# A change to a kernel

A Trainium2 kernel in raw Bass. Each change is traced through the code before it is run; then its result is given, and at the end why.

## The inputs

From the reference program:

~~~python
kernel_name = 'mk_decoder_preln_d1_seqx_r4_f0c4bc'
~~~

The reference program's inputs, by name, type and shape:

~~~text
x: float32 [16, 256, 512]
ctx_2048: float32 [16, 256, 512]
L0_attn_wq: float32 [512, 512]
L0_attn_wk: float32 [512, 128]
L0_attn_wv: float32 [512, 128]
L0_attn_wo: float32 [512, 512]
L0_xattn_theta_w: float32 [128, 256]
L0_xattn_theta_b: float32 [128]
L0_xattn_phi_w: float32 [128, 256]
L0_xattn_phi_b: float32 [128]
L0_xattn_g_w: float32 [128, 256]
L0_xattn_g_b: float32 [128]
L0_xattn_ln_gamma: float32 [128, 512]
L0_xattn_ln_beta: float32 [128, 512]
L0_xattn_out_w: float32 [256, 128]
L0_xattn_out_b: float32 [256]
L0_ffn_Wg: float32 [512, 8]
L0_ffn_w1: float32 [8, 512, 2048]
L0_ffn_w2: float32 [8, 2048, 512]
~~~

## The kernel

This version passes the check below. Parts that the changes do not touch are left out, as marked.

~~~python
from contextlib import ExitStack
import concourse.bass as bass
from concourse import mybir
F32 = mybir.dt.float32
F32R = mybir.dt.float32r
BF16 = mybir.dt.bfloat16
I32 = mybir.dt.int32
ALU = mybir.AluOpType
ACT = mybir.ActivationFunctionType
AX = mybir.AxisListType
P = 128
B, S, D = 16, 256, 512
NT = B * S // P
TPB = S // P
KD = D // P
H, G, HD = 32, 8, 16
REP = H // G
# ... lines 18 to 26 left out
ST = SLOTS // P
EPS = 1e-5
MASKED = -1e30
ONE = 1
CH = 4
def wait(eng, sem, value):
    if not (isinstance(value, int) and value <= 0):
        eng.wait_ge(sem, ONE + value)
def wait_apart(eng, sem, value, passed, start=ONE):
    if not (isinstance(value, int) and value <= 0):
        eng.wait_ge(sem, start + value).then_inc(passed, 1)
def f32(ap):
    return ap.bitcast(F32)
class Scope:
# ... lines 41 to 52 left out
    def sb(self, name, shape, dt=F32):
        return self.ctx.enter_context(self.nc.sbuf_tensor(name, shape, dt))
    def ps(self, name, shape, dt=F32):
        return self.ctx.enter_context(self.nc.psum_tensor(name, shape, dt))
    def sem(self, name):
        self.sems.append(self.nc.alloc_semaphore(name))
        return self.sems[-1]
# ... lines 60 to 62 left out
    def credit(self):
        engines = (self.nc.gpsimd, self.nc.scalar, self.nc.vector, self.nc.sync)
        for i, sem in enumerate(self.sems):
            engines[i % len(engines)].sem_inc(sem, ONE)
        self.nc.all_engine_barrier()
def split_passes(eng, out, lhs, rhs, first=True, last=True, **kw):
# ... lines 69 to 71 left out
def stage_constants(nc, io, t):
    with Scope(nc) as s:
        raw = {n: s.sb(f"raw_{n}", list(t[n][0].shape)) for n in t["split"]}
        ident_set, mask_set = s.sem("ident_zeroed"), s.sem("mask_zeroed")
        raw_loaded = {n: s.sem(f"raw_{n}_loaded") for n in t["split"]}
        tables_loaded = s.sem("tables_loaded")
        hi_done, lo_done = s.sem("weights_hi_done"), s.sem("weights_lo_done")
# ... lines 79 to 135 left out
def stage_qkv(nc, io, t):
    with Scope(nc) as s:
# ... lines 138 to 149 left out
        x_loaded = [s.sem(f"x_loaded{c}") for c in range(CH)]
        stats, moments, eps_added, rstd_ready = (s.sem(n) for n in ("stats", "moments", "eps_added", "rstd_ready"))
        xn_ready, xT_ready, xh_ready, xl_ready = (s.sem(n) for n in ("xn_ready", "xT_ready", "xh_ready", "xl_ready"))
        proj_ready, rot_cos, rot_sin, rot_done, v_done = (
            s.sem(n) for n in ("proj_ready", "rot_cos", "rot_sin", "rot_done", "v_done"))
        passed_pool, passed_dve = s.sem("qkv_passed_pool"), s.sem("qkv_passed_dve")
        s.credit()
        block = s.ctx.enter_context(nc.Block())
        steps = NT // CH
# ... lines 159 to 166 left out
        def _(sp):
            def load(j):
                for c in range(CH):
                    n = CH * j + c
                    wait(sp, xn_ready, n - CH + 1)
# ... lines 172 to 175 left out
        def _(pool):
# ... lines 177 to 182 left out
            def first():
                for n in range(2 * CH):
                    rstd_of(n, n % CH)
            def turn(j, split_next, norm_next):
                for c in range(CH):
                    n = CH * j + c
                    pool.wait_ge(rot_sin, ONE + 2 * n + 2)
                    wait_apart(pool, rot_cos, n + 1, passed_pool)
# ... lines 191 to 198 left out
        def _(act):
            def split_hi(n, c):
                act.wait_ge(xT_ready, ONE + n + 1)
                wait(act, proj_ready, n - CH + 1)
                act.activation(xh[c][:].rearrange("p k n -> p (k n)"), xT[c % 2][:], ACT.Copy).then_inc(xh_ready, 1)
            def first():
                for c in range(CH):
                    split_hi(c, c)
            def turn(j, split_next, norm_next):
                for c in range(CH):
                    n = CH * j + c
                    act.wait_ge(rot_sin, ONE + 2 * n + 2)
                    act.activation(t["v"][:, n, :, :],
                                   proj[c % 2][:, D + KVW:QKV].rearrange("p (g d) -> p g d", g=G),
                                   ACT.Copy).then_inc(v_done, 1)
# ... lines 214 to 217 left out
        def _(dve):
            def statistics(j, c):
                n = CH * j + c
                wait(dve, x_loaded[c], 16 * j)
# ... lines 222 to 224 left out
            def normalise(j, c):
                n = CH * j + c
                dve.wait_ge(rstd_ready, ONE + n + 1)
                wait(dve, xT_ready, n - CH + 1)
                dve.tensor_scalar(xn[:, c, :], x[:, c, :], mv[:, c, 0:1], rstd[:, c:c + 1],
                                  ALU.subtract, ALU.mult).then_inc(xn_ready, 1)
            def split_lo(n, c):
                dve.wait_ge(xh_ready, ONE + n + 1)
                dve.tensor_tensor(xl[c][:].rearrange("p k n -> p (k n)"), xT[c % 2][:],
                                  f32(xh[c][:]).rearrange("p k n -> p (k n)"), ALU.subtract).then_inc(xl_ready, 1)
            def first():
                for c in range(CH):
                    statistics(0, c)
                for c in range(CH):
                    normalise(0, c)
                for c in range(CH):
                    split_lo(c, c)
                    statistics(1, c)
                for c in range(CH):
                    normalise(1, c)
            def turn(j, split_next, norm_next):
                for c in range(CH):
                    n = CH * j + c
                    qk = proj[c % 2][:, 0:D + KVW].rearrange("p (h d) -> p h d", d=HD)
                    cs = rc[:, c % 2, :].rearrange("p (h d) -> p h d", d=HD)
                    sn = rs[:, c % 2, :].rearrange("p (h d) -> p h d", d=HD)
                    cos = t["cos"][:, c % TPB, :].unsqueeze(1).to_broadcast([P, H + G, HD])
                    dve.wait_ge(proj_ready, ONE + n + 1)
                    wait(dve, rot_done, 2 * (n - 1))
                    dve.tensor_tensor(cs, qk, cos, ALU.mult).then_inc(rot_cos, 1)
                    for half in range(2):
                        a, b = half * HD // 2, (1 - half) * HD // 2
                        sin = t["sin"][:, c % TPB, a:a + HD // 2].unsqueeze(1).to_broadcast([P, H + G, HD // 2])
                        dve.tensor_tensor(sn[:, :, a:a + HD // 2], qk[:, :, b:b + HD // 2], sin,
                                          ALU.mult).then_inc(rot_sin, 1)
# ... lines 260 to 267 left out
            turns(dve, first, turn)
        @block.tensor
        def _(pe):
            def transposes(n, c):
                pe.wait_ge(xn_ready, ONE + n + 1)
                wait(pe, xl_ready, n - 1)
# ... lines 274 to 276 left out
            def first():
                for c in range(CH):
                    transposes(c, c)
            def turn(j, split_next, norm_next):
                for c in range(CH):
                    n = CH * j + c
                    pe.wait_ge(xl_ready, ONE + n + 1)
                    wait(pe, v_done, n - 1)
                    for half in range(2):
                        a, b = half * 512, min(QKV, half * 512 + 512)
                        for k in range(KD):
                            m = split_passes(pe, proj[c % 2][:, a:b], (xh[c][:, k, :], xl[c][:, k, :]),
                                             [w[:, k, a:b] for w in t["wqkv"]], k == 0, k == KD - 1)
                    m.then_inc(proj_ready, 1)
                    if split_next:
                        transposes(n + CH, c)
            turns(pe, first, turn)
def stage_attention(nc, io, t):
    HALVES = 2 * B
# ... lines 296 to 303 stand in the diff
        nb = [s.sb(f"at_nb{i}", [P, 2, 2, REP, TPB]) for i in range(2)]
        mT = [s.sb(f"at_mT{i}", [32, P], F32R) for i in range(2)]
        pT = [s.sb(f"at_pT{i}", [P, REP, P]) for i in range(8)]
        vc = [s.sb(f"at_vc{i}", [P, TPB, G, 32]) for i in range(2)]
        raw = [s.sb(f"at_raw{i}", [P, TPB, D]) for i in range(2)]
        den = s.sb("at_den", [P, 64])
        rec = s.sb("at_rec", [P, 64])
        recb = s.sb("at_recb", [P, TPB, D])
# ... lines 312 to 333 stand in the diff
            first()
            for j in range(3):
                for e in range(2):
                    step(j, j // 2, j % 2, e)
            with eng.Fori(0, 5) as i:
                for k in range(2):
                    for e in range(2):
                        step(2 * i + 3 + k, i + 1 + k, 1 - k, e)
            for j in range(13, 19):
                for e in range(2):
# ... lines 344 to 375 stand in the diff
                    sp.dma_start(o_rec.rearrange("j (a b) -> (j a) b", b=64), rec[:]).then_inc(sm["rec_stored"], 16)
                if e == 1 and within(j - 2, 0, B):
                    b = j - 2
# ... lines 379 to 387 stand in the diff
                    for r in range(2):
                        sp.dma_start(f32(qs[i][64 * r + 48:64 * r + 49, :, :, :]).rearrange("p g h n -> p (g h n)"),
                                     f32(mT[i % 2][16 * r:16 * r + 16, :])).then_inc(m_loaded[i], 16)
                if e == 0 and within(j - 3, 0, B):
                    b = j - 3
                    wait_apart(sp, sm["rec_stored"], 16 * b + 16, passed_sp)
                    wait_apart(sp, sm["attn_done"], b, passed_sp)
                    sp.dma_start(recb[:].rearrange("p u n -> p (u n)"),
                                 o_rec.unsqueeze(1).to_broadcast([G, HD, TPB * D])).then_inc(sm["recb_loaded"], 16)
                if within(h - 3, 0, HALVES):
                    i, b, x = 1 - e, j - 2 + e, raw[1 - e]
                    wait_apart(sp, sm["sums_kept"], 2 * (h - 3) + 2, passed_sp)
                    sp.dma_start(o_den[(q + e) % 2, UN * i:UN * i + UN], x[HD:P:32, :, :].rearrange("p u n -> p (u n)"))\
                        .then_inc(raw_moved[i], 16)
                    for u in range(UN):
# ... lines 403 to 411 stand in the diff
                for u in range(UN):
                    wait_apart(pool, sm["probs"], h + u + 1, passed_pool)
                    x = pT[4 * set_slot + u]
                    pool.affine_select(out=x[:], in_=x[:], compare_op=ALU.is_ge, fill=0.0, base=0,
                                       pattern=[[0, REP], [1, P]], channel_multiplier=-1).then_inc(sm["masked"], 1)
            def stack_k(b):
                wait(pool, sm["k_turned"], 2 * b)
                k = t["k"][:, bass.ds(TPB * b, TPB), :].rearrange("p u (g d) -> p u g d", d=HD)
                pool.tensor_copy(kst[:, :, :, 0:HD], k).then_inc(sm["k_hi"], 1)
                pool.tensor_copy(kst[:, :, :, 2 * HD:3 * HD], k).then_inc(sm["k_hi"], 1)
# ... lines 422 to 438 stand in the diff
                        pool.wait_ge(raw_moved[r], ONE + 80 * b + 80)
                    pool.wait_ge(sm["recb_loaded"], ONE + 16 * b + 16)
                    x = t["act"][:, bass.ds(TPB * b, TPB), :]
                    pool.tensor_tensor(x, x, recb[:], ALU.mult).then_inc(sm["attn_done"], 1)
                if e == 0 and within(j + 1, 0, B):
                    stack_k(j + 1)
                if e == 1 and within(j, 0, B):
                    wait_apart(pool, sm["sums"], 3 * (h - 3), passed_pool)
                    pool.tensor_copy(vc[q][:, :, :, 0:HD], t["v"][:, bass.ds(TPB * j, TPB), :, :])\
                        .then_inc(sm["v_ready"], 1)
                if live:
                    mask(PIECES * (h - 2) + 8, (3 * e + 2) % 2)
# ... lines 451 to 470 stand in the diff
                    if within(h - 2, 0, HALVES):
                        for r in range(2):
                            n = 2 * p + r
                            slot = (PIECES * e + n) % 8
                            act.wait_ge(sm["shifted"], ONE + PIECES * (h - 2) + n + 1)
                            if r == 0 and p % 2 == 0:
                                wait(act, sm["sums"], 3 * (h - 2) + p // 2 - 1)
# ... lines 478 to 505 stand in the diff
                    if within(h, 0, HALVES):
                        for r in range(2):
                            n = 2 * p + r
# ... lines 509 to 552 stand in the diff
                    for u in range(TPB):
                        g = UN * (1 - e) + 2 * gh
# ... lines 555 to 570 stand in the diff
                        pe.matmul(banks[r][:, c, :], qs[i][rows, p % 2, n, width - P:width],
                                  ks[i][rows, p % 2, 0:width], start=True, stop=False, skip_group_check=True)
                for r in range(2):
                    pe.matmul(banks[r][:, :, width - P:width], t["identb"][:],
                              t["mask"][:].unsqueeze(1).to_broadcast([P, len(heads), P]), start=False, stop=True,
                              skip_group_check=True).then_inc(sm["scores"], 1)
            def shifted(h, i, p):
                kb, qb = BLOCKS[p // 2]
                for r in range(2):
                    n = 2 * p + r
                    rows = slice(64 * r, 64 * r + 49)
                    wait(pe, sm["probs"], PIECES * h + n - 2)
                    pe.matmul(st[n % 3][:], ks[i][rows, p % 2, kb * P:kb * P + P],
                              qs[i][rows, p % 2, :, qb * P:qb * P + P], start=True, stop=True)\
                        .then_inc(sm["shifted"], 1)
            def values(h, e, k, par):
                if k == 1:
                    pe.wait_ge(sm["probs"], ONE + PIECES * h + 8)
                else:
                    pe.wait_ge(sm["masked"], ONE + 8 * h + (4 if k == 0 else 8))
                if k == 0:
                    wait(pe, sm["sums_kept"], 2 * h)
                if k == 1:
                    pe.wait_ge(sm["sums_kept"], ONE + 2 * h + 1)
                for u in range(UN):
                    m = pe.matmul(pv[32 * u:32 * u + 32, :], vc[par][:, BLOCKS[k][0], UN * e + u, :],
# ... lines 597 to 612 stand in the diff
                for p in range(6):
                    if live_d:
                        shifted(h - 2, i_d, p)
# ... lines 616 to 626 stand in the diff
                        if e == 0:
                            pe.wait_ge(sm["v_ready"], ONE + j)
                        values(h - 2, e, 0, (q - 1) % 2)
                    if p == 5 and live_d:
                        values(h - 2, e, 1, (q - 1) % 2)
            steps(pe, first, step)
def stage_out_proj(nc, io, t):
    with Scope(nc) as s:
        x = s.sb("op_x", [P, CH, D])
        ah = [s.sb(f"op_ah{c}", [P, KD, P], F32R) for c in range(CH)]
        al = [s.sb(f"op_al{c}", [P, KD, P], F32R) for c in range(CH)]
        st6 = s.sb("op_st6", [P, CH, 6])
# ... lines 639 to 641 left out
        wo = [s.sb(f"op_wo_{p}", [P, KD, D], F32R) for p in ("hi", "lo")]
        y = [s.ps(f"op_y{c}", [P, D]) for c in range(CH)]
        x_loaded = [s.sem(f"op_x_loaded{c}") for c in range(CH)]
        wo_loaded = [s.sem(f"op_wo_loaded{k}") for k in range(2)]
        names = ("wo_hi", "wo_lo", "hi", "lo", "y_ready", "x1_done", "stats", "moments", "eps", "rstd_ready",
                 "mean_kept", "passed_pool", "passed_dve")
        sm = {n: s.sem("op_" + n) for n in names}
        s.credit()
        block = s.ctx.enter_context(nc.Block())
        steps = NT // CH
        def turns(eng, first, turn):
            first()
            turn(0, True)
            with eng.Fori(1, steps - 1) as j:
                turn(j, True)
            turn(steps - 1, False)
        @block.sync
        def _(sp):
            def load(j):
                for c in range(CH):
                    n = CH * j + c
                    wait(sp, sm["x1_done"], n - CH + 1)
                    sp.dma_start(x[:, c, :], io["x_tiles"][n]).then_inc(x_loaded[c], 16)
            for k in range(KD):
                wait(sp, sm["wo_lo"], k - 1)
                for c in range(KD):
                    rows = io["wo"][:, c, :].rearrange("(g h d) n -> h g d n", h=REP, d=HD)[k]
                    sp.dma_start(raw[k % 2][32 * c:32 * c + 32, :], rows).then_inc(wo_loaded[k % 2], 16)
            load(0)
            with sp.Fori(1, steps) as j:
                load(j)
        @block.gpsimd
        def _(pool):
            def turn(j):
                for c in range(CH):
# ... lines 677 to 679 left out
                    wait_apart(pool, sm["eps"], n + 1, sm["passed_pool"])
# ... lines 681 to 686 left out
        def _(act):
            def split_hi(n, c):
                wait(act, sm["y_ready"], n - CH + 1)
                act.activation(ah[c][:].rearrange("p k n -> p (k n)"), t["act"][:, n, :], ACT.Copy)\
                    .then_inc(sm["hi"], 1)
            def first():
                for k in range(KD):
                    act.wait_ge(wo_loaded[k % 2], ONE + 64 * (k // 2) + 64)
                    act.activation(wo[0][:, k, :], raw[k % 2][:], ACT.Copy).then_inc(sm["wo_hi"], 1)
                for c in range(CH):
                    split_hi(c, c)
# ... lines 698 to 703 left out
        def _(dve):
            def split_lo(n, c):
                dve.wait_ge(sm["hi"], ONE + n + 1)
                dve.tensor_tensor(al[c][:].rearrange("p k n -> p (k n)"), t["act"][:, n, :],
                                  f32(ah[c][:]).rearrange("p k n -> p (k n)"), ALU.subtract).then_inc(sm["lo"], 1)
            def first():
                for k in range(KD):
                    dve.wait_ge(sm["wo_hi"], ONE + k + 1)
                    dve.tensor_tensor(wo[1][:, k, :], raw[k % 2][:], f32(wo[0][:, k, :]), ALU.subtract)\
                        .then_inc(sm["wo_lo"], 1)
                for c in range(CH):
                    split_lo(c, c)
            def turn(j, ahead):
                for c in range(CH):
# ... lines 718 to 725 left out
                    wait(dve, sm["mean_kept"], n - CH + 1)
# ... lines 727 to 730 left out
        def _(pe):
            def first():
                pe.wait_ge(sm["wo_lo"], ONE + KD)
            def turn(j, ahead):
                for c in range(CH):
                    n = CH * j + c
                    pe.wait_ge(sm["lo"], ONE + n + 1)
                    wait(pe, sm["x1_done"], n - CH + 1)
# ... lines 739 to 743 left out
def stage_cross(nc, io, t):
# ... lines 745 to 747 left out
    with Scope(nc) as s:
# ... lines 749 to 756 left out
        bank = [[s.ps(f"cx_bank{c}_{i}", [P, 512]) for i in range(4)] for c in range(CB)]
# ... lines 758 to 772 left out
        ctx_loaded = [s.sem(f"ctx_loaded{c}") for c in range(CB)]
        stored = [s.sem(f"cx_stored{c}") for c in range(CB)]
# ... lines 775 to 780 left out
        sm = {n: s.sem("cx_" + n) for n in names}
        s.credit()
        block = s.ctx.enter_context(nc.Block())
        steps = B // CB
# ... lines 785 to 796 left out
        def _(sp):
            def load(j):
                for c in chains:
                    wait(sp, sm["ctx_res"], CB * j + c + 1 - CB)
# ... lines 801 to 815 left out
            for c in chains:
                sp.wait_ge(stored[c], ONE + 32 * steps)
        @block.gpsimd
        def _(pool):
            def front(j):
                for c in chains:
                    n = CB * j + c
                    wait_apart(pool, sm["ctx_hi"], n + 1, sm["passed_pool"])
                    pool.tensor_tensor(R1[c][:, 2:4, :], ctx_in[c][:], f32(R1[c][:, 0:2, :]),
                                       ALU.subtract).then_inc(sm["ctx_lo"], 1)
            def middle(j):
                for c in chains:
                    n = CB * j + c
                    wait_apart(pool, stored[c], 32 * j, sm["passed_pool"])
# ... lines 830 to 851 left out
        def _(act):
            def ctx_hi(j):
                for c in chains:
                    n = CB * j + c
                    act.wait_ge(ctx_loaded[c], ONE + 16 * j + 16)
                    wait(act, sm["tx"], n + 1 - CB)
                    act.activation(R1[c][:, 0:2, :], ctx_in[c][:], ACT.Copy).then_inc(sm["ctx_hi"], 1)
            def xin_hi(j, c):
                n = CB * j + c
                act.wait_ge(sm["xin"], ONE + TPB * (n + 1))
                wait(act, sm["tx"], n + 1 - CB)
                act.activation(R1[c][:, 4:6, :], xin[c][:], ACT.Copy).then_inc(sm["xin_hi"], 1)
            def latent_hi(j, name):
                r2, at, bias = r2_of[name], bank_of[name], bias_of[name]
                for c in chains:
# ... lines 867 to 871 left out
                    else:
                        act.activation(R2[c][:, r2, :], bank[c][at][:], ACT.Copy).then_inc(sm[name + "_hi"], 1)
# ... lines 874 to 879 left out
            def middle(j):
# ... lines 881 to 887 left out
                for c in chains:
                    n = CB * j + c
                    for i in range(NTT):
                        act.wait_ge(sm["turned"], ONE + NTT * n + i + 1)
                        act.activation(R1[c][:, i, :], bank[c][i][:], ACT.Copy).then_inc(sm["pT_hi"], 1)
            def tail(j, ahead):
# ... lines 894 to 910 left out
                for c in chains:
                    n = CB * j + c
                    for u in range(TPB):
                        act.wait_ge(sm["x3T"], ONE + TPB * n + u + 1)
                        act.activation(R3[c][:, u, :], bank[c][u][:], ACT.Copy).then_inc(sm["x3_hi"], 1)
                for c in chains:
                    n = CB * j + c
                    act.wait_ge(sm["lgT"], ONE + n + 1)
                    act.activation(lgT[c][:], bank[c][0][0:E, 0:TPB * P].rearrange("e (u n) -> e u n", u=TPB),
                                   ACT.Copy).then_inc(sm["lgT_kept"], 1)
            turns(act, front, middle, tail)
        @block.vector
        def _(dve):
            def norm_input(j, c):
                n = CB * j + c
                for u in range(TPB):
                    dve.tensor_scalar(xin[c][:, u, :], t["act"][:, TPB * n + u, :],
                                      t["mean1"][:, TPB * n + u, :], t["rstd1"][:, TPB * n + u, :],
                                      ALU.subtract, ALU.mult).then_inc(sm["xin"], 1)
# ... lines 930 to 934 left out
            def latent_lo(j, name):
                r2, at, bias = r2_of[name], bank_of[name], bias_of[name]
                for c in chains:
# ... lines 938 to 943 left out
                    else:
                        dve.tensor_tensor(R2[c][:, r2 + 1, :], bank[c][at][:], f32(R2[c][:, r2, :]),
                                          ALU.subtract).then_inc(sm[name + "_lo"], 1)
# ... lines 947 to 953 left out
            def middle(j):
                def maximum(c, i):
                    n = CB * j + c
                    dve.wait_ge(sm["scores"], ONE + NTT * n + i + 1)
# ... lines 958 to 1163 left out
def stage_route(nc, io, t):
    with Scope(nc) as s:
# ... lines 1166 to 1190 left out
        sm = {n: s.sem("rt_" + n) for n in names}
# ... lines 1192 to 1212 left out
        def _(dve):
# ... lines 1214 to 1224 left out
            TT(ex[:], lg[:], tiles(red[:, 0, :]), ALU.subtract).then_inc(sm["exp_in"], 1)
# ... lines 1226 to 1247 left out
            step, a = 1, 0
            while step < NT:
                TT(scan[1 - a][:, step:, :], scan[a][:, step:, :], scan[a][:, :NT - step, :], ALU.add)
                link(dve.tensor_copy(scan[1 - a][:, :step, :], scan[a][:, :step, :]))
                step, a = 2 * step, 1 - a
# ... lines 1253 to 1274 left out
def stage_experts(nc, io, t):
    with Scope(nc) as s:
# ... lines 1277 to 1291 left out
        filled = s.sb("ex_filled", [P, ST])
# ... lines 1293 to 1297 left out
        raw_loaded = [s.sem(f"raw_loaded{r}") for r in range(RW)]
# ... lines 1299 to 1306 left out
        sm = {n: s.sem("ex_" + n) for n in names}
# ... lines 1308 to 1324 left out
        def _(sp):
            def load(e, f):
                wait(sp, sm["w_lo"], 2 * (NF * e + f - RW) + 2 if f >= RW else 2 * NF * e)
# ... lines 1328 to 1338 left out
        def _(pool):
            def gather(n, r, first):
                if not first:
                    wait_apart(pool, sm["x_turned"], n - 1, sm["passed_pool"])
                pool.tensor_copy(gi[r][:], slot_gather[:, bass.ds(n, 1)]).then_inc(sm["idx_col"], 1)
                wait_apart(pool, sm["idx_col"], n + 1, sm["passed_pool"])
# ... lines 1345 to 1354 left out
            for i in range(2, BT):
                pool.tensor_copy(rows_in[:, i:i + 1], slot_gather[:, i:i + 1]).then_inc(sm["idx_col"], 1)
                pool.wait_ge(sm["idx_col"], ONE + i + 1)
                pool.indirect_dma_start(ys[:, i, :], None, io["xn3"][:, :],
                                        bass.IndirectOffsetOnAxis(rows_in[:, i:i + 1], 0)).then_inc(early[i - 2], 16)
            for i in range(BT, BT + 2):
                gather(i, i % 2, False)
            with pool.Fori(0, E) as e:
                for b in range(2):
                    m = 2 * e + b
                    pool.tensor_copy(rows_in[:], slot_gather[:, bass.ds(BT * m, BT)]).then_inc(sm["row_cols"], 1)
                    pool.tensor_copy(rows_out[:], slot_scatter[:, bass.ds(BT * m, BT)]).then_inc(sm["row_cols"], 1)
                    wait_apart(pool, sm["row_cols"], 2 * m + 2, sm["passed_pool"])
# ... lines 1368 to 1373 left out
                    for i in range(BT):
                        wait_apart(pool, sm["rows_done"], BT * (m + 1) + i + 1, sm["passed_pool"])
                        pool.indirect_dma_start(io["out_rows"][:, :],
                                                bass.IndirectOffsetOnAxis(rows_out[:, i:i + 1], 0), ys[:, i, :], None,
                                                bounds_check=B * S - 1, oob_is_err=False).then_inc(rows_stored, 16)
                    wait_apart(pool, rows_stored, 16 * BT * (m + 1), sm["passed_pool"], start=0)
# ... lines 1380 to 1382 left out
        def _(act):
# ... lines 1384 to 1388 left out
            def split_hi(e, f):
                act.wait_ge(raw_loaded[f % RW], ONE + (32 * ((NF * e + f - f % RW) // RW + 1) if isinstance(e, int) else
                            e * (32 * NF // RW) + 32 * (f // RW + 1)))
                wait(act, sm["used"], 2 * NF * e - NF + f + 1 if not isinstance(e, int) or e else 0)
                act.activation(w1[0][:, f, :, :].rearrange("p k n -> p (k n)"), raw[:, f % RW, 0, :], ACT.Copy)\
                    .then_inc(sm["w_hi"], 1)
                act.activation(w2[0][:, f, :], raw[:, f % RW, 1, :], ACT.Copy).then_inc(sm["w_hi"], 1)
# ... lines 1396 to 1411 left out
        def _(dve):
            def turn_lo(m, b, i):
                dve.wait_ge(sm["x_hi"], ONE + BT * m + i + 1)
                dve.tensor_tensor(xT[b][1][:, :, i * P:(i + 1) * P],
                                  turning_bank(m, i)[:].rearrange("p (k n) -> p k n", k=KD),
                                  f32(xT[b][0][:, :, i * P:(i + 1) * P]), ALU.subtract).then_inc(sm["x_lo"], 1)
# ... lines 1418 to 1424 left out
            def add_rows(m):
                wait_apart(dve, rows_loaded, 16 * BT * (m + 1), sm["passed_dve"], start=0)
                wait_apart(dve, sm["used"], NF * (m + 1), sm["passed_dve"])
                for i in range(BT):
                    dve.scalar_tensor_tensor(ys[:, i, :], acc[i][:], slot_gate[:, bass.ds(BT * m + i, 1)], ys[:, i, :],
                                             ALU.mult, ALU.add).then_inc(sm["rows_done"], 1)
            def expert(e):
                for b in range(2):
                    m = 2 * e + b
                    for f in range(NF):
                        dve.wait_ge(sm["h_hi"], ONE + NF * m + f + 1)
                        dve.scalar_tensor_tensor(h[f % 2][1][:], hid[:, :, 0:HB], 0.0, f32(h[f % 2][0][:]),
                                                 ALU.max, ALU.subtract).then_inc(sm["h_lo"], 1)
# ... lines 1438 to 1451 left out
            dve.tensor_scalar(filled[:], xb[:, 0:ST], float(B * S), None, ALU.is_lt).then_inc(sm["filled"], 1)
# ... lines 1453 to 1455 left out
            dve.wait_ge(sm["filled"], ONE + 1)
            dve.tensor_tensor(slot_gather[:, 0:ST], xb[:, 0:ST], filled[:], ALU.mult).then_inc(sm["slots_ready"], 1)
# ... lines 1458 to 1463 left out
        def _(pe):
            def turn(m, i, parity, first):
# ... lines 1466 to 1473 left out
                else:
                    pe.wait_ge(gathered[r], first * (16 * BT) + 16 * ((parity * BT + i) // 2 + 1 - early_of_ring[r]))
                bank = turning_bank(m, i)
                if bank is xb:
                    wait(pe, sm["x_lo"], n)
# ... lines 1479 to 1518 left out
def decoder_layer(nc, io):
    with Scope(nc) as s:
# ... lines 1521 to 1531 left out
        with Scope(nc) as a:
# ... lines 1533 to 1541 left out
            shapes = {"theta_w": [P, TPB, LAT], "phi_w": [P, TPB, LAT], "g_w": [P, TPB, LAT],
                      "out_w": [P, S], "router_w": [P, KD, E]}
            for n, shape in shapes.items():
                t[n] = [a.sb(f"{n}_{p}", shape, F32R) for p in ("hi", "lo")]
            with Scope(nc) as q:
                t["k"] = q.sb("k", [P, NT, KVW])
                t["v"] = q.sb("v", [P, NT, G, HD])
                t["cos"] = q.sb("cos", [P, TPB, HD])
                t["sin"] = q.sb("sin", [P, TPB, HD])
                with Scope(nc) as w:
                    t["wqkv"] = [w.sb(f"wqkv_{p}", [P, KD, QKV], F32R) for p in ("hi", "lo")]
                    t["x"] = w.sb("x_in", [P, CH, D])
                    t["split"] = ["wqkv", *shapes]
                    stage_constants(nc, io, t)
                    stage_qkv(nc, io, t)
                stage_attention(nc, io, t)
            stage_out_proj(nc, io, t)
            stage_cross(nc, io, t)
            stage_route(nc, io, t)
        stage_experts(nc, io, t)
def build(nc, arrays, out):
    io = {}
    for name, (shape, dt) in arrays.items():
        io[name] = nc.dram_tensor(f"in_{name}_dram", shape, dt, kind="ExternalInput").ap()
# ... lines 1566 to 1572 stand in the diff
    io["ctx_tiles"] = io["ctx"].rearrange("b (u p) d -> b p u d", p=P)
    io["x2_tiles"] = out.rearrange("b (u p) d -> b p u d", p=P)
    io["xn3_tiles"] = xn3.rearrange("(b u p) d -> b p u d", u=TPB, p=P)
    io["out_rows"] = out.rearrange("b s d -> (b s) d")
    decoder_layer(nc, io)
def kernel(x, ctx_2048, L0_attn_wq, L0_attn_wk, L0_attn_wv, L0_attn_wo, L0_xattn_theta_w, L0_xattn_theta_b,
           L0_xattn_phi_w, L0_xattn_phi_b, L0_xattn_g_w, L0_xattn_g_b, L0_xattn_ln_gamma, L0_xattn_ln_beta,
           L0_xattn_out_w, L0_xattn_out_b, L0_ffn_Wg, L0_ffn_w1, L0_ffn_w2):
    import numpy as np
    import concourse.bacc as bacc
    from concourse.bass_utils import run_bass_kernel_spmd
    order = np.concatenate([np.arange(0, HD, 2), np.arange(1, HD, 2)])
    def halves(w):
        w = np.asarray(w)
        return w.reshape(D, -1, HD)[:, :, order].reshape(D, -1)
# ... lines 1588 to 1590 left out
    inv_freq = (1.0 / 10000.0 ** (np.arange(0, HD, 2, dtype=np.float32) / HD)).astype(np.float32)
    angle = np.arange(S, dtype=np.float32)[:, None] * inv_freq[None, :]
    cos, sin = np.cos(angle).astype(np.float32), np.sin(angle).astype(np.float32)
    def position_tiles(a):
        return np.ascontiguousarray(a.reshape(TPB, P, HD).transpose(1, 0, 2))
# ... lines 1596 to 1622 left out
~~~

## The check

Each version is built for the chip and then run in the instruction-level simulator with its race detector on. The run must end, and the outputs must be finite and agree with the reference within bounds. A version can fail by a data race, a semaphore race, a deadlock, NaN or inf, wrong values, a read of memory that it has not written, or a refusal by the build. The simulator fills memory that was never written with NaN and refuses most reads of bytes that still belong to an earlier tile.

## Change 1, to the kernel above

~~~diff
--- before.py
+++ after.py
@@ -296,8 +296,7 @@
     UN = 4
     PIECES = 12
     with Scope(nc) as s:
-        q_in = s.sb("at_q_in", [P, TPB, D])
-        qT = [s.sb(f"at_qT_{p}", [P, REP, S], F32R) for p in ("hi", "lo")]
+        qst = [s.sb(f"at_qst{i}", [P, TPB, REP, UN, 64], F32R) for i in range(2)]
         kst = s.sb("at_kst", [P, TPB, G, 64], F32R)
         qs = [s.sb(f"at_qs{i}", [P, 2, REP, S], F32R) for i in range(4)]
         ks = [s.sb(f"at_ks{i}", [P, 2, S], F32R) for i in range(4)]
@@ -312,22 +311,21 @@
         st = [s.ps(f"at_st{i}", [P, REP, P]) for i in range(3)]
         ring = [s.ps(f"at_ring{i}", [P, D]) for i in range(4)]
         pv = s.ps("at_pv", [P, D])
-        q_rows, o_den, o_rec = io["q_rows"], io["o_den"], io["o_rec"]
-        names = ("q_in_loaded", "q_turned", "q_hi", "q_lo", "k_turned", "k_kept", "m_turned", "m_kept", "k_hi",
-                 "k_stacked", "q_stored", "scores", "maxima", "shifted", "probs", "masked", "v_ready", "sums",
+        o_den, o_rec = io["o_den"], io["o_rec"]
+        names = ("q_hi", "q_stacked", "q_turned", "q_act", "q_dve", "k_turned", "k_kept", "m_turned", "m_kept", "k_hi",
+                 "k_stacked", "scores", "maxima", "shifted", "probs", "masked", "v_ready", "sums",
                  "sums_kept", "den_loaded", "den_turned", "rec_stored", "recb_loaded", "attn_done", "filled")
         sm = {n: s.sem("at_" + n) for n in names}
-        q_loaded = [s.sem(f"at_q_loaded{i}") for i in range(4)]
         m_loaded = [s.sem(f"at_m_loaded{i}") for i in range(4)]
         raw_moved = [s.sem(f"at_raw_moved{i}") for i in range(2)]
         passed_pool, passed_dve, passed_sp = (s.sem("at_passed_" + n) for n in ("pool", "dve", "sp"))
         s.credit()
         block = s.ctx.enter_context(nc.Block())
         BLOCKS = ((0, 0), (0, 1), (1, 1))
-        TURNS = (("s0", "s1", "m", "s2", "s3", "q0", "s4", "s5", "s6", "s7", "q1", "s8", "s9", "k", "s10", "s11"),
-                 ("s0", "s1", "m", "s2", "s3", "s4", "s5", "s6", "s7", "k", "s8", "s9", "s10", "s11"))
-        def bank(q, e, name):
-            return ring[(2 * q + TURNS[e].index(name)) % 4]
+        TURNS = ("s0", "s1", "m", "qa", "s2", "s3", "s4", "s5", "qb", "qc", "s6", "s7", "s8", "s9", "qd", "k", "s10", "s11")
+        QUERIES = {"qa": (0, 0), "qb": (0, 2), "qc": (1, 0), "qd": (1, 2)}
+        def bank(e, name):
+            return ring[(2 * e + TURNS.index(name)) % 4]
         def within(x, low, high):
             return not isinstance(x, int) or low <= x < high
         def steps(eng, first, step):
@@ -344,32 +342,8 @@
                     step(j, j // 2, j % 2, e)
         @block.sync
         def _(sp):
-            def load_q(b):
-                wait_apart(sp, sm["q_turned"], 2 * b, passed_sp)
-                sp.dma_start(q_in[:], t["act"][:, bass.ds(TPB * b, TPB), :]).then_inc(sm["q_in_loaded"], 16)
-            def store_q(b, par):
-                wait_apart(sp, sm["q_hi"], 2 * b + 2, passed_sp)
-                wait_apart(sp, sm["q_lo"], 2 * b + 2, passed_sp)
-                for c in range(3):
-                    sp.dma_start(q_rows[par, :, c], f32(qT[c // 2][:]).rearrange("p h n -> p (h n)"))\
-                        .then_inc(sm["q_stored"], 16)
-            def load_stack(b, par, e, i, free):
-                wait_apart(sp, sm["q_stored"], 48 * b + 48, passed_sp)
-                if free is not None:
-                    wait_apart(sp, sm["shifted"], free, passed_sp)
-                for r in range(2):
-                    sp.dma_start(f32(qs[i][64 * r:64 * r + 48, :, :, :]).rearrange("p g h n -> p g (h n)"),
-                                 q_rows[par, UN * e + r:UN * e + UN:2].rearrange("g c d n -> (c d) g n"))\
-                        .then_inc(q_loaded[i], 16)
-            def first():
-                load_q(0)
-                load_q(1)
-                store_q(0, 0)
-                load_stack(0, 0, 0, 0, None)
             def step(j, w, q, e):
                 h = 2 * j + e
-                if e == 1 and within(j + 2, 0, B):
-                    load_q(j + 2)
                 if e == 0 and within(j - 3, 0, B):
                     wait_apart(sp, sm["den_turned"], j - 3 + 1, passed_sp)
                     wait_apart(sp, sm["recb_loaded"], 16 * (j - 3), passed_sp)
@@ -379,9 +353,6 @@
                     for i in range(2):
                         wait_apart(sp, raw_moved[i], 80 * b + 80, passed_sp)
                     sp.dma_start(den[:], o_den[q].rearrange("j (a b) -> (j a) b", b=64)).then_inc(sm["den_loaded"], 16)
-                if within(h + 1, 0, HALVES):
-                    load_stack(j + e, (q + e) % 2, 1 - e, (2 * q + e + 1) % 4,
-                               PIECES * (h - 2) if within(h, 3, HALVES) else None)
                 if within(h - 1, 0, HALVES):
                     wait_apart(sp, sm["m_kept"], h, passed_sp)
                     i = (2 * q + e - 1) % 4
@@ -403,9 +374,7 @@
                         row = 64 * i + HD * u
                         sp.dma_start(t["act"][row:row + HD, bass.ds(TPB * b, TPB), :],
                                      x[32 * u:32 * u + HD, :, :]).then_inc(raw_moved[i], 16)
-                if e == 0 and within(j + 1, 0, B):
-                    store_q(j + 1, (q + 1) % 2)
-            steps(sp, first, step)
+            steps(sp, lambda: None, step)
         @block.gpsimd
         def _(pool):
             def mask(h, set_slot):
@@ -422,17 +391,33 @@
                 wait_apart(pool, sm["k_hi"], 2 * b + 1, passed_pool)
                 pool.tensor_tensor(kst[:, :, :, HD:2 * HD], k, f32(kst[:, :, :, 0:HD]),
                                    ALU.subtract).then_inc(sm["k_stacked"], 1)
+            def stack_q(h, e, b):
+                wait_apart(pool, sm["q_turned"], 4 * h - 4, passed_pool)
+                q = t["act"][:, bass.ds(TPB * b, TPB), :].rearrange("p u (h g d) -> p (u h) g d", h=REP, g=G)
+                q = q[:, :, UN * e:UN * e + UN, :]
+                x = qst[e][:].rearrange("p u h g c -> p (u h) g c")
+                pool.tensor_copy(x[:, :, :, 0:HD], q).then_inc(sm["q_hi"], 1)
+                pool.tensor_copy(x[:, :, :, HD:2 * HD], q).then_inc(sm["q_hi"], 1)
+                wait_apart(pool, sm["q_hi"], 2 * h + 1, passed_pool)
+                pool.tensor_tensor(x[:, :, :, 2 * HD:3 * HD], q, f32(x[:, :, :, 0:HD]),
+                                   ALU.subtract).then_inc(sm["q_stacked"], 1)
             def first():
+                for x in qst:
+                    pool.memset(f32(x[:, :, :, :, 48:64]), 0.0).then_inc(sm["filled"], 1)
                 pool.memset(f32(kst[:, :, :, 48:64]), 1.0).then_inc(sm["filled"], 1)
                 for x in vc:
                     pool.memset(x[:], 1.0).then_inc(sm["filled"], 1)
-                pool.wait_ge(sm["filled"], ONE + 3)
+                pool.wait_ge(sm["filled"], ONE + 5)
                 stack_k(0)
+                for e in range(2):
+                    stack_q(e, e, 0)
             def step(j, w, q, e):
                 h = 2 * j + e
                 live = within(h - 2, 0, HALVES)
                 if live:
                     mask(PIECES * (h - 2), (3 * e) % 2)
+                if within(h + 2, 0, HALVES):
+                    stack_q(h + 2, e, j + 1)
                 if e == 1 and within(j - 3, 0, B):
                     b = j - 3
                     for r in range(2):
@@ -451,20 +436,19 @@
             steps(pool, first, step)
         @block.scalar
         def _(act):
-            def q_hi(b, rd, x):
-                act.wait_ge(sm["q_turned"], ONE + 2 * b + rd + 1)
-                if rd == 0:
-                    wait(act, sm["q_stored"], 48 * b)
-                act.activation(qT[0][:, 2 * rd:2 * rd + 2, :].rearrange("p h n -> p (h n)"), x[:], ACT.Copy,
-                               scale=HD ** -0.5).then_inc(sm["q_hi"], 1)
+            def keep_q(h, i, name, x, n):
+                act.wait_ge(sm["q_turned"], ONE + 4 * h + 1 + sorted(QUERIES).index(name))
+                gh, c = QUERIES[name]
+                act.activation(qs[i][:, gh, c:c + 2, :].rearrange("p h n -> p (h n)"), x[:], ACT.Copy,
+                               scale=HD ** -0.5).then_inc(sm["q_act"], 1)
             def keep_sums(h, qb, i, b):
                 act.wait_ge(sm["sums"], ONE + 3 * h + (1 if qb == 0 else 3))
                 if qb == 0:
                     wait(act, raw_moved[i], 80 * b)
                 act.activation(raw[i][:, qb, :], pv[:], ACT.Copy).then_inc(sm["sums_kept"], 1)
             def first():
-                for rd in range(2):
-                    q_hi(0, rd, bank(1, 0, f"q{rd}"))
+                for n, name in enumerate(("qa", "qb", "qd")):
+                    keep_q(0, 0, name, bank(1, name), n)
             def step(j, w, q, e):
                 h = 2 * j + e
                 for p in range(6):
@@ -478,28 +462,28 @@
                             act.activation(pT[slot][:], st[n % 3][:], ACT.Exp).then_inc(sm["probs"], 1)
                     if p == 0 and within(h - 1, 0, HALVES):
                         act.wait_ge(sm["m_turned"], ONE + h)
-                        act.activation(mT[(e - 1) % 2][:], bank(q, e, "m")[0:32, 0:P], ACT.Copy).then_inc(sm["m_kept"], 1)
+                        act.activation(mT[(e - 1) % 2][:], bank(e, "m")[0:32, 0:P], ACT.Copy).then_inc(sm["m_kept"], 1)
                     if p == 2 and within(h - 3, 0, HALVES):
                         keep_sums(h - 3, 1, (e - 3) % 2, j - 2 + e)
                     if p == 4 and within(h - 2, 0, HALVES):
                         keep_sums(h - 2, 0, e, j - 1)
-                    if e == 0 and p in (1, 3) and within(j + 1, 0, B):
-                        q_hi(j + 1, p // 2, bank(q, e, f"q{p // 2}"))
+                    if p % 2 == 0 and within(h + 1, 0, HALVES):
+                        name = ("qa", "qb", "qd")[p // 2]
+                        keep_q(h + 1, (2 * q + e + 1) % 4, name, bank(e, name), p // 2)
             steps(act, first, step)
         @block.vector
         def _(dve):
-            def q_lo(b, rd, x):
-                dve.wait_ge(sm["q_hi"], ONE + 2 * b + rd + 1)
-                part = [y[:, 2 * rd:2 * rd + 2, :].rearrange("p h n -> p (h n)") for y in qT]
-                dve.scalar_tensor_tensor(part[1], x[:], HD ** -0.5, f32(part[0]), ALU.mult, ALU.subtract)\
-                    .then_inc(sm["q_lo"], 1)
+            def keep_q(h, i, x):
+                dve.wait_ge(sm["q_turned"], ONE + 4 * h + 3)
+                gh, c = QUERIES["qc"]
+                dve.tensor_scalar(qs[i][:, gh, c:c + 2, :].rearrange("p h n -> p (h n)"), x[:], HD ** -0.5, None,
+                                  ALU.mult).then_inc(sm["q_dve"], 1)
             def keep_k(h, i, x):
                 dve.wait_ge(sm["k_turned"], ONE + h + 1)
                 dve.tensor_copy(ks[i][:].rearrange("p g n -> p (g n)"), x[:]).then_inc(sm["k_kept"], 1)
             def first():
-                for rd in range(2):
-                    q_lo(0, rd, bank(1, 0, f"q{rd}"))
-                keep_k(0, 0, bank(1, 1, "k"))
+                keep_q(0, 0, bank(1, "qc"))
+                keep_k(0, 0, bank(1, "k"))
             def step(j, w, q, e):
                 h = 2 * j + e
                 for p in range(6):
@@ -509,44 +493,46 @@
                             heads, qb = (slice(0, REP), 0) if p < 2 else (slice(p // 2 * 2 - 2, p // 2 * 2), 1)
                             dve.wait_ge(sm["scores"], ONE + PIECES * h + n + 1)
                             dve.tensor_reduce(nb[e][:, r, p % 2, heads, qb],
-                                              bank(q, e, f"s{n}")[:].rearrange("p (h k) -> p h k", h=heads.stop - heads.start),
+                                              bank(e, f"s{n}")[:].rearrange("p (h k) -> p h k", h=heads.stop - heads.start),
                                               AX.X, ALU.max, negate=True).then_inc(sm["maxima"], 1)
-                    if e == 0 and p in (1, 3) and within(j + 1, 0, B):
-                        q_lo(j + 1, p // 2, bank(q, e, f"q{p // 2}"))
-                    if p == 4 - e and within(h + 1, 0, HALVES):
-                        keep_k(h + 1, (2 * q + e + 1) % 4, bank(q, e, "k"))
-                    if e == 1 and p == 4 and within(j - 2, 0, B):
+                    if p == 2 and within(h + 1, 0, HALVES):
+                        keep_q(h + 1, (2 * q + e + 1) % 4, bank(e, "qc"))
+                    if p == 4 and within(h + 1, 0, HALVES):
+                        keep_k(h + 1, (2 * q + e + 1) % 4, bank(e, "k"))
+                    if e == 1 and p == 5 and within(j - 2, 0, B):
                         dve.wait_ge(sm["den_loaded"], ONE + 16 * (j - 2) + 16)
                         wait_apart(dve, sm["rec_stored"], 16 * (j - 2), passed_dve)
                         dve.reciprocal(rec[:], den[:]).then_inc(sm["den_turned"], 1)
             steps(dve, first, step)
         @block.tensor
         def _(pe):
-            def taken(j, q, e, name):
-                h, at = 2 * j + e, TURNS[e].index(name)
-                last, back = (TURNS[e][at - 4], 0) if at >= 4 else (TURNS[1 - e][at - 4], 1)
-                h = h - back
+            def taken(h, e, name):
+                at = TURNS.index(name)
+                last, h = TURNS[at - 4], h if at >= 4 else h - 1
                 if last[0] == "s" and within(h, 0, HALVES):
                     pe.wait_ge(sm["maxima"], ONE + PIECES * h + int(last[1:]) + 1)
                 if last == "m" and within(h - 1, 0, HALVES):
                     pe.wait_ge(sm["m_kept"], ONE + h)
                 if last == "k" and within(h + 1, 0, HALVES):
                     pe.wait_ge(sm["k_kept"], ONE + h + 2)
-                if last[0] == "q" and within(j + 1, 0, B):
-                    pe.wait_ge(sm["q_lo"], ONE + 2 * j + 2 + int(last[1:]) + 1)
-                return bank(q, e, name)
-            def turn_q(j, q, rd):
-                x = taken(j, q, 0, f"q{rd}")
-                if rd == 0:
-                    pe.wait_ge(sm["q_in_loaded"], ONE + 16 * (j + 1) + 16)
+                if last == "qc" and within(h + 1, 0, HALVES):
+                    pe.wait_ge(sm["q_dve"], ONE + h + 2)
+                if last in ("qa", "qb", "qd") and within(h + 1, 0, HALVES):
+                    pe.wait_ge(sm["q_act"], ONE + 3 * h + 4 + ("qa", "qb", "qd").index(last))
+                return bank(e, name)
+            def turn_q(h, e, name):
+                x = taken(h, e, name)
+                gh, c = QUERIES[name]
+                if name == "qa":
+                    pe.wait_ge(sm["q_stacked"], ONE + h + 2)
                 for a in range(2):
                     for u in range(TPB):
-                        c = 2 * rd + a
-                        m = pe.transpose(x[:, a * S + u * P:a * S + u * P + P], q_in[:, u, c * P:c * P + P],
+                        m = pe.transpose(x[:, a * S + u * P:a * S + u * P + P],
+                                         f32(qst[1 - e][:, u, c + a, 2 * gh:2 * gh + 2, :]).rearrange("p g c -> p (g c)"),
                                          t["ident"][:])
                 m.then_inc(sm["q_turned"], 1)
-            def turn_k(j, q, e):
-                x = taken(j, q, e, "k")
+            def turn_k(h, j, e):
+                x = taken(h, e, "k")
                 if e == 1:
                     pe.wait_ge(sm["k_stacked"], ONE + j + 2)
                 for gh in range(2):
@@ -555,16 +541,16 @@
                         m = pe.transpose(x[:, gh * S + u * P:gh * S + u * P + P],
                                          f32(kst[:, u, g:g + 2, :]).rearrange("p g c -> p (g c)"), t["ident"][:])
                 m.then_inc(sm["k_turned"], 1)
-            def turn_m(j, q, e):
-                x = taken(j, q, e, "m")
-                pe.wait_ge(sm["maxima"], ONE + PIECES * (2 * j + e - 1) + PIECES)
+            def turn_m(h, e):
+                x = taken(h, e, "m")
+                pe.wait_ge(sm["maxima"], ONE + PIECES * h)
                 pe.transpose(x[0:32, 0:P], nb[1 - e][:].rearrange("p r g h u -> p (r g h u)"), t["ident"][:])\
                     .then_inc(sm["m_turned"], 1)
             def score(j, q, e, p):
                 i = 2 * q + e
                 width = P if p < 2 else S
                 heads = range(REP) if p < 2 else range(p // 2 * 2 - 2, p // 2 * 2)
-                banks = [taken(j, q, e, f"s{2 * p + r}")[:].rearrange("p (h k) -> p h k", k=width) for r in range(2)]
+                banks = [taken(2 * j + e, e, f"s{2 * p + r}")[:].rearrange("p (h k) -> p h k", k=width) for r in range(2)]
                 for c, n in enumerate(heads):
                     for r in range(2):
                         rows = slice(64 * r, 64 * r + 48)
@@ -597,16 +583,18 @@
                                   pT[(PIECES * e + 4 * k + u) % 8][:], start=k < 2, stop=k != 1)
                 m.then_inc(sm["sums"], 1)
             def first():
-                for rd in range(2):
-                    turn_q(-1, 1, rd)
-                pe.wait_ge(sm["q_lo"], ONE + 2)
-                turn_k(-1, 1, 1)
+                for name in sorted(QUERIES):
+                    turn_q(-1, 1, name)
+                pe.wait_ge(sm["q_act"], ONE + 3)
+                pe.wait_ge(sm["q_dve"], ONE + 1)
+                turn_k(-1, -1, 1)
             def step(j, w, q, e):
                 h = 2 * j + e
                 live_s, live_d = within(h, 0, HALVES), within(h - 2, 0, HALVES)
                 i_s, i_d = (2 * q + e) % 4, (2 * q + e - 2) % 4
                 if live_s:
-                    pe.wait_ge(q_loaded[i_s], ONE + 32 * w + 32)
+                    pe.wait_ge(sm["q_act"], ONE + 3 * h + 3)
+                    pe.wait_ge(sm["q_dve"], ONE + h + 1)
                     pe.wait_ge(sm["k_kept"], ONE + h + 1)
                 if live_d:
                     pe.wait_ge(m_loaded[i_d], ONE + 32 * (w - 1 + q) + 32)
@@ -616,11 +604,12 @@
                     if live_s:
                         score(j, q, e, p)
                     if p == 0 and within(h - 1, 0, HALVES):
-                        turn_m(j, q, e)
-                    if e == 0 and p in (1, 3) and within(j + 1, 0, B):
-                        turn_q(j, q, p // 2)
-                    if p == 4 - e and within(h + 1, 0, HALVES):
-                        turn_k(j, q, e)
+                        turn_m(h, e)
+                    if within(h + 1, 0, HALVES):
+                        for name in {0: ("qa",), 2: ("qb", "qc"), 4: ("qd",)}.get(p, ()):
+                            turn_q(h, e, name)
+                    if p == 4 and within(h + 1, 0, HALVES):
+                        turn_k(h, j, e)
                     if p == 1 and within(h - 3, 0, HALVES):
                         values(h - 3, 1 - e, 2, (q + e) % 2)
                     if p == 3 and live_d:
@@ -1566,7 +1555,6 @@
     xn3 = nc.dram_tensor("xn3_dram", [B * S, D], F32, kind="Internal").ap()
     io["table"] = nc.dram_tensor("slot_table_dram", [SLOTS + TOPK * B * S, 2], I32, kind="Internal").ap()
     io["xn3"] = xn3
-    io["q_rows"] = nc.dram_tensor("q_rows_dram", [2, G, 3, HD, REP * S], F32, kind="Internal").ap()
     io["o_den"] = nc.dram_tensor("o_den_dram", [2, G, TPB * D], F32, kind="Internal").ap()
     io["o_rec"] = nc.dram_tensor("o_rec_dram", [G, TPB * D], F32, kind="Internal").ap()
     io["x_tiles"] = io["x"].rearrange("b (u p) d -> (b u) p d", p=P)
~~~

### Trace

1. The hunks in order.
- Buffers: `q_in` and `qT` go. Two `qst` tiles of [P, 2, 4, 4, 64] F32R arrive.
- Names: `q_loaded`, `q_in_loaded`, `q_lo` and `q_stored` go. `q_stacked`, `q_act` and `q_dve` arrive. One 18-entry `TURNS` and `QUERIES` replace the two lists.
- SP: `load_q`, `store_q` and `load_stack` go.
- Pool: `stack_q`, two memsets, and `filled` awaited at 5.
- ACT: `keep_q` for qa, qb, qd. DVE: `keep_q` for qc, `keep_k` at p 4, reciprocal at p 5.
- PE: `taken`, `turn_q`, `turn_k`, `turn_m` and the step waits are re-indexed.
- DRAM: `q_rows` goes.

2. Does the new layout carry the same numbers? Formerly `qs[64r.., gi]` held group 4e+2gi+r with rows hi, hi, lo. Now `stack_q` writes columns 0:16 hi, 16:32 hi, 32:48 `q - hi`, for groups 4e..4e+3. `turn_q` takes `2 * gh:2 * gh + 2`, so rows 64r.. hold local group 2gh+r, which is the same group. Heads are `c + a`, landing at `a * S + u * P`, and go to `qs[i][:, gh, c:c+2, :]`, 512 columns. The operand is [128, 128]. `HD ** -0.5` is 0.25, so scaling after the split is exact for hi and lo. The values match.

3. Who writes every byte the transpose reads? Columns 48:64 come from the two memsets. Filled increments are 2+1+2 = 5, and the wait is `ONE + 5`. The transposed zeros land in rows 48..63 of `qs`. Row 48 is then overwritten by the `m_loaded` DMA.

4. Is `stack_q` ordered within Pool? The subtraction waits `q_hi` 2h+1, the first copy of head h: 1, 3, and 63 for h=31. PE waits only on `q_stacked`; can the second copy be unfinished? The Trainium skill's GPSIMD reference says a core starts instruction N+1 only after its share of N, and completion joins all eight cores. Both instructions work lane by lane on the same partitions, so completion of the subtraction implies the second copy.

5. Can `qst[e]` be overwritten before PE reads it? `stack_q(h + 2, e, j + 1)` waits `q_turned` 4h+4. Heads 0..h make exactly 4(h+1). In `first()` the values -4 and 0 skip the wait. At h=0 it waits 4, at h=29 it waits 120. PE at step h waits `q_stacked` h+2, which means head h+1 is stacked: 1 at h=-1, 2 at h=0, 32 at h=30. It closes.

6. Banks. With 18 entries a step advances the ring by 2, so `2 * e` is right, and 36 is 0 mod 4. Indices: s0 0, s1 1, m 2, qa 3, s2 4, s3 5, s4 6, s5 7, qb 8, qc 9, s6 10, s7 11, s8 12, s9 13, qd 14, k 15, s10 16, s11 17. PE issues in that order. Predecessors: s0←qd, s1←k, m←s10, qa←s11, s4←m, s5←qa, s8←qb, s9←qc, k←s7. Counts: after qa `q_act` 3h+4, after qd 3h+6, after qc `q_dve` h+2. All equal the increments for head h+1.

7. First trip: qa, qb, qc, qd, k use banks 1, 2, 3, 0, 1. PE waits `q_act` 3 and `q_dve` 1 before k reuses bank 1. At h=0, m is skipped, so s4 in bank 2 has no wait through `taken`; the bank's earlier user is qb, covered by `q_act` 3 at the step's start. Bank 3's qc is covered by `q_dve` 1.

8. Last trip, h=31: the q and k turns are absent. Does s8 overwrite s2 unread, since `last` is qb and skips? s6 before it waited for the maximum of s4, count 372+5, and DVE makes s2 and s3 first; s9 over s3 closes likewise. s5 over the previous s11 is covered by `turn_m`, which waits maxima 372. This suspicion closes by neighbours rather than by its own wait.

9. `qs` slot reuse. The removed `load_stack` waited on `shifted`. Now `keep_q(h + 1)` writes the slot of head h-3. PE runs `shifted(h - 3)` in step h-1, before the step-h transposes, and the TensorE page of the Trainium skill says matmuls complete in program order. So `q_turned` implies those reads and the earlier row-48 DMA, awaited through `m_loaded`. The new row-48 DMA waits `m_kept`, which follows scores, which followed `q_act` 3h+3 and `q_dve` h+1 for that head. ACT and DVE write disjoint quarters.

10. `t["act"]`: SP writes attention rows of batch b once `sums_kept` reaches 4b+2 at ACT step 2b+3. Could `stack_q(2b + 1)` still be reading? ACT already waited in step 2b for `q_turned` of head 2b+1, which follows `q_stacked`. It is finished.

11. Were other SP orders held by removed waits? `o_den` for b is rewritten from step (b+1, 1), after SP at (b+1, 0) waited `den_turned` b-1, which covers the read for b-2. `den`, `rec` and `recb` keep their own waits. `mT` reuse follows `shifted` seen by ACT in the earlier step.

12. Cycle check at a middle step h=8. ACT: exps 0, 1, m, qa; exps 2..5, sums of head 5, qb; exps 6..9, sums of head 6, qd. PE: s5 needs qa, s8 needs qb, s9 needs DVE's qc; each was turned at an earlier p. `values(...,2)` at p 1 needs Pool's previous step. Pool's `stack_q(10)` needs `q_turned` 36, from PE step 7. `stack_k(5)` needs `k_turned` 10, PE step 8 p 4, while values at p 3 needs only the first mask, issued earlier. The reciprocal at p 5 waits for a DMA that depends on step (j, 0) work. No cycle.

13. `q_turned` order is sorted: qa 1, qb 2, qc 3, qd 4. ACT waits 4h+1, +2, +4 and DVE 4h+3, each matching.

14. Legality: Pool touches SBUF only. `(u h)` merges (512 = 4·128; 1024 = 4·256). The memset has four free dimensions that merge. The scaled reads go from PSUM to SBUF with one tensor input. PSUM remains 3+4+1 banks.

15. Space: 12 KiB leaves and 16 KiB enters, +4 KiB per partition. The stage's own tiles come to about 94 KiB, `k`, `v` and tables 32 KiB, and probably 64 KiB of `act`. Declarations of the outer tiles are left out, so the total cannot be formed.

16. Forecast: the riskiest new access is `keep_q` writing a `qs` slot without a `shifted` wait; `act.wait_ge(sm["q_turned"], ...)` closes it through PE order. No fault was found; unseen space is the residue.

Verdict before the run: it passes the check (chance of passing: 80 in 100).

### Result

The version passed the check. It also gave the right result on a Trainium2 chip.

## Why change 1 passed

A near version failed with a data race:

~~~text
PsumBankConflict: PSUM bank conflict (core 0): Activation READ(at_ring1) and the earlier PE WRITE(at_ring1) both use PSUM bank 4, partitions 0-31, and nothing orders them: the earlier instruction is PE instruction #916 and engine Activation is only synchronized with PE instructions through #900.
Prior Instruction I-4097 :  PE Matmult out=[dt.float32@at_ring1_set+384:[[512, 128], [1, 128]]] in=[dt.float32@ident_set:[[128, 128], [1, 128]], dt.float32@at_kst_set+640:[[1024, 128], [1, 128]]] start_tensor_calc=True stop_tensor_calc=True is_transpose=True tile_size=(128, 128) tile_position=(0, 0)  update:S[at_k_turned]++1
[cut]
~~~

From that version to this one:

~~~diff
--- before.py
+++ after.py
@@ -586,4 +586,6 @@
                 for name in sorted(QUERIES):
                     turn_q(-1, 1, name)
+                pe.wait_ge(sm["q_act"], ONE + 3)
+                pe.wait_ge(sm["q_dve"], ONE + 1)
                 turn_k(-1, -1, 1)
             def step(j, w, q, e):
~~~

In `first()` the query and key transposes share the ring. With `ring[(2 * e + TURNS.index(name)) % 4]` and e = 1, qa, qb, qc, qd and k fall in banks 1, 2, 3, 0 and 1. The key transposes therefore overwrite the bank from which ACT's `keep_q` takes qa.

`taken` cannot guard this. The predecessor of k is s7, and at h = -1 `within(h, 0, HALVES)` is false, so it waits for nothing. `k_stacked` orders Pool before PE and says nothing of ACT. What closes the place is `pe.wait_ge(sm["q_act"], ONE + 3)` before `turn_k(-1, -1, 1)`.

The near version lacks that line and the `q_dve` wait. Its message names a PE write of `at_ring1` from `at_kst_set` that updates `at_k_turned`, unordered with an ACT read of `at_ring1`. The reader is likely the first `keep_q` for qa: it is ACT's only reader of that ring bank at startup. The deciding rule is in the message and in the Trainium skill's PSUM page: two engines on one bank and quadrant must be ordered.

The `q_dve` wait guards qc in bank 3, which k does not touch. Step 0 repeats it before any score, so by the code it is not the line that closes this conflict (removing it alone: not run).

In the loop, `taken` and the maxima waits guard reuse.

The trace in hindsight. The forecast was right. Step 7 decided it: it placed the five startup transposes in "banks 1, 2, 3, 0, 1" and tied the reuse of bank 1 to `q_act` 3, the fault that the near version shows. Steps 6 and 8 close the later reuses; the recount gives the same predecessors, 372 and 377 for the last trip. Step 16 named the `qs` slot as the riskiest access, and step 9 does close it, but the near version broke at the ring bank instead. Step 15 left the space total open, with `act` put at "probably 64 KiB" because its declaration is left out; the build's success settles that it fits. The pass also settles the operand forms of step 14 for the build.

To carry over. When transposes move into a shared PSUM ring, map the prologue's entries to banks by hand: the range guard in a helper such as `taken` can skip the wait there, so each reused bank needs a wait that covers its reader, its own or a neighbour's.
